# A change to a kernel

A Trainium2 kernel in Tile for eight cores. Each change is traced through the code before it is run; then its result is given, and at the end why.

## The inputs

From the reference program:

~~~python
kernel_name = 'mk_decoder_preln_d1_seqx_r4_0ad0e3'
~~~

The reference program's inputs, by name, type and shape, before any split over the cores:

~~~text
x: bfloat16 [8, 512, 256]
ctx_512: bfloat16 [8, 512, 128]
L0_attn_W_qkv: bfloat16 [768, 256]
L0_attn_b_qkv: bfloat16 [768]
L0_attn_W_out: bfloat16 [256, 256]
L0_attn_b_out: bfloat16 [256]
L0_xattn_Wk: bfloat16 [256, 256]
L0_xattn_bk: bfloat16 [256]
L0_xattn_Wq: bfloat16 [256, 256]
L0_xattn_bq: bfloat16 [256]
L0_xattn_Wv: bfloat16 [256, 256]
L0_xattn_bv: bfloat16 [256]
L0_xattn_Wck: bfloat16 [128, 256]
L0_xattn_bck: bfloat16 [256]
L0_xattn_Wcq: bfloat16 [256, 256]
L0_xattn_bcq: bfloat16 [256]
L0_xattn_Wcv: bfloat16 [128, 256]
L0_xattn_bcv: bfloat16 [256]
L0_xattn_Wp: bfloat16 [256, 256]
L0_xattn_bp: bfloat16 [256]
L0_ffn_Wg: bfloat16 [256, 16]
L0_ffn_w1: bfloat16 [16, 256, 1024]
L0_ffn_w2: bfloat16 [16, 1024, 256]
~~~

## The kernel

This version passes the check below. Parts that the changes do not touch are left out, as marked.

~~~python
import numpy as np
import ml_dtypes
import concourse.bass as bass
import concourse.tile as tile
from concourse import mybir
from concourse.libnrt import PhysicalAddress, get_dma_mask_from_physical, logical_to_physical_core_id
F32 = mybir.dt.float32
F16 = mybir.dt.float16
BF = mybir.dt.bfloat16
I32 = mybir.dt.int32
ALU = mybir.AluOpType
ACTF = mybir.ActivationFunctionType
AX = mybir.AxisListType
PSUM = bass.MemoryType.PSUM
NH = 16
BLK = 64
NOV = 7
NSLOT = NH * BLK + NOV * BLK
NPAIR = 12
CAP = 256
NRES = 13
LO, HI = 1e-30, 1e30
def input_shard_spec():
    ax = ("core_a", "core_b", "hbm")
    return {"x": (ax, None, None), "ctx_512": (ax, None, None)}
# ... lines 26 to 54 left out
    par = (p[:, None] // 16 % 2 == np.arange(2)[None, :]).astype(np.float32)
# ... lines 56 to 74 left out
def kernel(tc, ins, outs):
    nc = tc.nc
    out = outs[0]
    V, S, G, T = nc.vector, nc.scalar, nc.gpsimd, nc.tensor
# ... lines 79 to 86 left out
    W = lambda n: ins["L0_attn_" + n]
    X = lambda n: ins["L0_xattn_" + n]
# ... lines 89 to 92 left out
    with es:
        pool = lambda name, bufs=1, **k: es.enter_context(tc.tile_pool(name=name, bufs=bufs, **k))
        per = pool("per")
        wp = pool("ffnw")
        x2 = per.tile([128, 4, 256], F32, name="x2")
        xn3 = per.tile([128, 4, 256], F16, name="xn3")
        ohb = per.tile([128, 4, 16], BF, name="ohb")
        gate = per.tile([128, 4], F32, name="gate")
        lg3 = per.tile([128, 16], F32, name="lg3")
        st3 = per.tile([128, 4], F32, name="st3")
        rks = per.tile([128, 5, 16], F32, name="rks")
        slotS = per.tile([128, 4], F32, name="slotS")
        fix3 = per.tile([128, 1], F32, name="fix3")
        nr3 = per.tile([128, 1], F32, name="nr3")
        lall = per.tile([128, 12, 16], F32, name="lall")
        cf = per.tile([128, f32_np.shape[1]], F32, name="cf")
        cba = per.tile([128, 384], BF, name="cba")
        cbb = per.tile([128, 256], BF, name="cbb")
        iota_h = per.tile([128, NSLOT], F16, name="iota_h")
        ch = per.tile([128, h16_np.shape[1]], F16, name="ch")
        low = per.tile([1, 8], F32, name="low")
        mhalf = per.tile([128, 4], F32, name="mhalf")
        cfs = lambda n: cf[:, fo[n][0]:fo[n][1]]
        ident_b, rot_b, upper_b, ones_b = cba[:, 0:128], cba[:, 128:384], cbb[:, 0:128], cbb[:, 128:256]
        ident_h, dup_h = ch[:, 0:128], ch[:, 128:256]
        w1s = wp.tile([128, NRES, 2, 1024], BF, name="w1s")
        psS = pool("psS", bufs=2, space=PSUM)
        dxt = []
        w2s = wp.tile([128, NRES, 8, 256], BF, name="w2s")
        def attention_phase():
            at = contextlib.ExitStack()
            with at:
                ap_ = at.enter_context(tc.tile_pool(name="att", bufs=1))
                wk = at.enter_context(tc.tile_pool(name="wk", bufs=2))
                pp = at.enter_context(tc.tile_pool(name="pp", bufs=6))
                psA = at.enter_context(tc.tile_pool(name="psA", bufs=2, space=PSUM))
                psM = at.enter_context(tc.tile_pool(name="psM", bufs=2, space=PSUM))
                _phase(ap_, wk, pp, psA, psM)
        def _phase(ap_, wk, pp, psA, psM):
            ET = mybir.EngineType
# ... lines 133 to 136 left out
            def mm_ps(shape, dt=F32):
                return psM.tile(shape, dt, name="mm", tag="mm")
            xw_ = ap_.tile([128, 10, 256], BF, name="xw_", tag="sx")
# ... lines 140 to 143 left out
            cs = ap_.tile([128, 512], F32, name="cs", tag="cs")
            nc.scalar.dma_start(out=cs[:], in_=d_cs[:, :])
            nc.sync.dma_start(out=ch[:], in_=d_h16[:, :])
            bv6 = ap_.tile([6, 128], BF, name="bv6", tag="bv6")
            nc.sync.dma_start(out=bv6[:], in_=W("b_qkv")[:].rearrange("(r p) -> r p", p=128))
            bias_bc = ap_.tile([128, 5, 256], BF, name="bias_bc")
            for i, ap in enumerate((W("b_qkv")[512:768], W("b_out")[:])):
                nc.sync.dma_start(out=bias_bc[:, i, :], in_=ap.partition_broadcast(128))
            wout = ap_.tile([128, 2, 256], BF, name="wout", tag="wout")
            nc.sync.dma_start(out=wout[:], in_=W("W_out")[:, :].rearrange("(r p) d -> p r d", p=128))
            ctx_bf = ap_.tile([128, 4, 128], BF, name="ctx_bf", tag="ctx_bf")
            nc.sync.dma_start(out=ctx_bf[:], in_=ins["ctx_512"][0].rearrange("(t p) d -> p t d", p=128))
            bv8 = ap_.tile([8, 128], BF, name="bv8")
# ... lines 157 to 159 left out
            for n in ("Wck", "Wcv", "Wcq", "Wk", "Wq", "Wv", "Wp"):
                k = 1 if n in ("Wck", "Wcv") else 2
                xw[n] = ap_.tile([128, k, 256], BF, name="x" + n)
                nc.sync.dma_start(out=xw[n][:], in_=X(n)[:, :].rearrange("(k p) f -> p k f", p=128))
# ... lines 164 to 167 left out
            wg_b = ap_.tile([128, 2, 16], BF, name="wg_b")
# ... lines 169 to 175 left out
            def ln_stats(src, mv):
                st = wk.tile([128, 6], F32, name="st")
                V.bn_stats(st[:], src)
                V.bn_aggr(mv, st[:])
            def ln_rstd(var, n):
                rs = wk.tile([128, n], F32, name="rs%d" % n)
                G.tensor_scalar_add(rs[:], var, 1e-5)
                rinst[0] = G.tensor_tensor(rs[:], rs[:], mhalf[:, 0:n], op=ALU.pow)
                return rs
            def evac(eng, dst, src):
                if eng is S:
                    S.copy(dst, src)
                else:
                    V.tensor_copy(dst, src)
            def transpose_to(dst, src, ident, dt, eng):
                ps = mm_ps([128, 2, 128], dt)
                for kt in range(2):
                    T.transpose(ps[:, kt, :], src[:, kt * 128:(kt + 1) * 128], ident)
                evac(eng, dst, ps[:])
            qbds = [ap_.tile([128, 16, 128], F16, name="qbd%d" % i) for i in range(3)]
            kT1 = ap_.tile([128, 4, 512], F16, name="kT1")
            qT1 = ap_.tile([128, 4, 512], F16, name="qT1")
            V1 = ap_.tile([128, 4, 16, 17], F16, name="V1")
            wxT = ap_.tile([128, 4096], F16, name="wxT", tag="sh4")
# ... lines 200 to 203 left out
            woT = ap_.tile([128, 2, 256], F16, name="woT")
            x1 = ap_.tile([128, 4, 256], F32, name="x1")
# ... lines 206 to 209 left out
            def warm(n, cols=512):
                for _ in range(n):
                    T.matmul(dps[:, 0:cols], lhsT=qbds[1][:, 0, :], rhs=qbds[1][:, 1:1 + cols // 128, :], start=True, stop=True)
            dps = psA.tile([128, 512], F32, name="av", tag="av")
# ... lines 214 to 216 left out
            mv4 = ap_.tile([128, 4, 2], F32, name="mv4")
            rs4 = []
            for h in range(2):
                sts = [wk.tile([128, 6], F32, name="st") for _ in range(2)]
# ... lines 221 to 224 left out
                rs = wk.tile([128, 2], F32, name="rs2")
# ... lines 226 to 230 left out
            pst = psA.tile([128, 4, 2, 128], F16, name="av", tag="av")
            def xnorm(t):
                V.tensor_scalar(xns[:, t, :], x_bf[:, t, :], mv4[:, t, 0:1], rs4[t // 2][:, t % 2:t % 2 + 1], op0=ALU.subtract, op1=ALU.mult)
            wps = [psS.tile([128, 2, 2, 256], F32, name="s", tag="s") for _ in range(2)]
            def wrot(which, r):
                for kt in range(2):
                    T.matmul(wps[which][:, r, kt], lhsT=wqkv[:, 2 * which + r, kt * 128:(kt + 1) * 128], rhs=rot_b, start=True, stop=True)
            def wevac(eng, which, r):
                evac(eng, wqkT[:, which, :, r * 256:(r + 1) * 256], wps[which][:, r])
            def xnt(h, eng):
                for t in (2 * h, 2 * h + 1):
                    for kt in range(2):
                        T.transpose(pst[:, t, kt, :], xns[:, t, kt * 128:(kt + 1) * 128], ident_h)
                evac(eng, xnT[:, :, h * 256:(h + 1) * 256].rearrange("p k (t q) -> p k t q", t=2), pst[:, 2 * h:2 * h + 2].rearrange("p t k q -> p k t q"))
            for t in range(4):
                xnorm(t)
# ... lines 247 to 252 left out
            bcol = ap_.tile([128, 6], BF, name="bcol")
# ... lines 254 to 261 left out
            bext = ap_.tile([128, 2, 4], F32, name="bext")
            S.copy(bext[:], bext_ps[:])
            xnt(1, V)
            G.memset(qbds[2][:], 0.0)
            def wtrans(dst, src, base, eng):
                ps = mm_ps([128, 2, 256], BF)
                for kt in range(2):
                    for r in range(2):
                        T.transpose(ps[:, kt, r * 128:(r + 1) * 128], src[:, base + r, kt * 128:(kt + 1) * 128], ident_b)
                evac(eng, dst, ps[:])
            qas = {}
            def projq(g, c0, c1):
                ps = mm_ps([128, c1 - c0])
                for kt in range(2):
                    T.matmul(ps[:], lhsT=wqkT[:, 0, kt, g * 128:(g + 1) * 128], rhs=xnT[:, kt, c0:c1], start=kt == 0, stop=kt == 1)
                qas[g] = wk.tile([128, 512], F16, name="qa")
                V.scalar_tensor_tensor(qas[g][:, c0:c1], ps[:], bext[:, 0, g:g + 1], cs[:, c0:c1], op0=ALU.add, op1=ALU.mult)
            def projk(g):
                ps = mm_ps([128, 512])
                for kt in range(2):
                    T.matmul(ps[:], lhsT=wqkT[:, 1, kt, g * 128:(g + 1) * 128], rhs=xnT[:, kt, :], start=kt == 0, stop=kt == 1)
                V.scalar_tensor_tensor(kT1[:, g, :], ps[:], bext[:, 1, g:g + 1], cs[:], op0=ALU.add, op1=ALU.mult)
            def dupq(g, c0, c1):
                ps = mm_ps([128, c1 - c0])
                T.matmul(ps[:], lhsT=dup_h, rhs=qas[g][:, c0:c1], start=True, stop=True)
                S.copy(qT1[:, g, c0:c1], ps[:])
            def projv1(t):
                ps = mm_ps([128, 256])
                for kt in range(2):
                    T.matmul(ps[:], lhsT=xnT[:, kt, t * 128:(t + 1) * 128], rhs=wvT[:, kt, :], start=kt == 0, stop=kt == 1)
                V.tensor_tensor(V1[:, t, :, 0:16], hv(ps[:]), bview(0), op=ALU.add)
            def build1(t, buf, g=None, G_=None):
                b4 = buf[:].rearrange("p (G r a) q -> p G r a q", r=4, a=2)
                for r in range(4):
                    rows = slice(32 * r, 32 * r + 32)
                    if g is not None:
                        V.tensor_copy(b4[rows, g // 2, r, g % 2, :], qT1[rows, g, t * 128:(t + 1) * 128])
                    elif G_ is not None:
                        V.tensor_copy(b4[rows, G_, r, :, :], qT1[rows, 2 * G_:2 * G_ + 2, t * 128:(t + 1) * 128])
                    else:
                        V.tensor_copy(b4[rows, :, r, :, :], qT1[rows, :, t * 128:(t + 1) * 128].rearrange("p (G a) q -> p G a q", a=2))
            def build2(qT, t, buf):
                b4 = buf[:].rearrange("p (G r a) q -> p G r a q", r=4, a=2)
                for r in range(4):
                    rows = slice(32 * r, 32 * r + 32)
                    V.tensor_copy(b4[rows, :, r, :, :], qT[rows, :, :, t * 128:(t + 1) * 128])
            bg = []
            done = set()
            clock = [0]
            eager = [False]
            def step(ent):
                try:
                    d = next(ent[0])
                    ent[1] = clock[0] + (1 if d is None else d)
                except StopIteration:
                    bg.remove(ent)
            def add_bg(gen, delay=1, key=None):
                bg.append([gen, clock[0] + delay, key])
            def pump():
                clock[0] += 1
                for ent in list(bg):
                    if ent[1] <= clock[0]:
                        step(ent)
                        if not eager[0]:
                            return
            def require(key):
                while key not in done:
                    step(([e for e in bg if e[2] == key] or bg)[0])
            def scores(kT, qbd, hpg, causal, t, banks):
                ps = psS.tile([128, 2, 4, 128], F32, name="s", tag="s")
                for b, (h0, g, k) in enumerate(banks):
                    if hpg == 4:
                        q = qbd[:].rearrange("p (G r a) q -> p G r a q", r=4, a=2)[:, g // 2, :, g % 2, :]
                    else:
                        q = qbd[:, h0:h0 + 4, :]
                    T.matmul(ps[:, b], lhsT=kT[:, g, k * 128:(k + 1) * 128], rhs=q, start=True, stop=True)
                P = pp.tile([128, 2, 4, 128], BF, name="P", tag="P")
                S.activation(P[:], ps[:], ACTF.Exp, scale=0.25)
                if causal and banks[0][2] == t:
                    G.affine_select(out=P[:], in_=P[:], pattern=[[0, 8], [1, 128]], compare_op=ALU.is_ge, fill=0.0, base=0, channel_multiplier=-1)
                return P
            def av(P, Vx, acc, banks, first, last):
                for b, (h0, g, k) in enumerate(banks):
                    for r in range(4):
                        T.matmul(acc[:, h0 + r, :], lhsT=P[:, b, r, :], rhs=Vx[:, k, h0 + r, :], start=first and b == 0 and r == 0, stop=last and b == len(banks) - 1 and r == 3, skip_group_check=True)
            pend = []
            def flush(now):
                while True:
                    due = [e for e in pend if e[0] <= now]
                    if not due:
                        return
                    e = min(due, key=lambda x: x[0])
                    pend.remove(e)
                    e[1]()
            def attention(kT, qbd, Vx, t, hpg, causal, idx, finish, hook, pre, lag=2):
                acc = psA.tile([128, 16, 17], F32, name="av", tag="av")
                nk = t + 1 if causal else 4
                if hpg == 4:
                    us = [[(4 * g, g, k), (4 * g, g, k + 1)] for g in range(4) for k in range(0, nk, 2)]
                else:
                    us = [[(8 * g, g, k), (8 * g + 4, g, k)] for k in reversed(range(nk)) for g in range(2)]
                issued = [0]
                for i, banks in enumerate(us):
                    pre(i)
                    P = scores(kT, qbd, hpg, causal, t, banks)
                    flush(clock[0])
                    def go(P=P, banks=banks):
                        issued[0] += 1
                        if idx == 11 and issued[0] == len(us):
                            dxt.append(psS.tile([128, 2, 512], F32, name="s", tag="s"))
                            fill_queue(range(3))
                            disp(2)
                        av(P, Vx, acc, banks, issued[0] == 1, issued[0] == len(us))
                        if issued[0] == len(us):
                            add_bg(finish(acc, idx), 3, "xp%d" % idx)
                    pend.append((clock[0] + (5 if causal and banks[0][2] == t else lag), go))
                    if i == hook[0]:
                        hook[1]()
                    pump()
            def normalise(acc, idx, dst):
                rec = wk.tile([128, 16, 1], F32, name="rec")
                V.reciprocal(rec[:], acc[:, :, 16:17])
                V.tensor_copy(lall[:, idx, :], acc[:, :, 16])
                V.tensor_tensor(dst, acc[:, :, 0:16], rec[:].to_broadcast([128, 16, 16]), op=ALU.mult)
            def out_proj(o, w, dst, res):
                oT = wk.tile([128, 2, 128], F16, name="oT")
                transpose_to(oT[:], o, ident_h, F16, V)
                yield 2
                ps = mm_ps([128, 256])
                for kt in range(2):
                    T.matmul(ps[:], lhsT=oT[:, kt, :], rhs=w[:, kt, :], start=kt == 0, stop=kt == 1)
                V.tensor_tensor(dst, ps[:], res, op=ALU.add)
            kTT = ap_.tile([128, 2, 2, 512], F16, name="kTT")
            VV = ap_.tile([128, 4, 32, 17], F16, name="VV", tag="sx")
            kT2, kTc, V2, VC = kTT[:, 0], kTT[:, 1], VV[:, :, 0:16, :], VV[:, :, 16:32, :]
            b8 = ap_.tile([128, 8], F32, name="b8")
            bm = ap_.tile([128, 2, 8], F32, name="bm")
            def prelude():
                with tc.issue_after(last_pow.ins):
                    for t in range(4):
                        G.tensor_tensor(xb[:, t, :], x_bf[:, t, :], bias_bc[:, 1, :], op=ALU.add)
                    G.iota(iota_h[:], pattern=[[1, NSLOT]], base=1, channel_multiplier=0, allow_small_or_imprecise_dtypes=True)
                    G.memset(VC[:, :, :, 16:17], 1.0)
                    G.memset(V2[:, :, :, 16:17], 1.0)
                wtrans(woT[:], wout, 0, V)
                yield
                ps = mm_ps([128, 8], BF)
                T.transpose(ps[:], bv8[:], ident_b[:8, :8])
                V.tensor_copy(b8[:], ps[:])
                for a in range(2):
                    V.tensor_scalar(bm[:, a, :], b8[:], cfs("par")[:, a:a + 1], None, op0=ALU.mult)
            def context():
                cT = ap_.tile([128, 4, 128], BF, name="cT")
                ps = mm_ps([128, 4, 128], BF)
                for t in range(4):
                    T.transpose(ps[:, t, :], ctx_bf[:, t, :], ident_b)
                V.tensor_copy(cT[:], ps[:])
                yield
                for g in range(2):
                    ps = mm_ps([128, 512])
                    T.matmul(ps[:], lhsT=xw["Wck"][:, 0, g * 128:(g + 1) * 128], rhs=cT[:], start=True, stop=True)
                    V.tensor_scalar_add(kTc[:, g, :], ps[:], b8[:, g:g + 1])
                    yield
                for t in range(4):
                    ps = mm_ps([128, 256])
                    T.matmul(ps[:], lhsT=cT[:, t, :], rhs=xw["Wcv"][:, 0, :], start=True, stop=True)
                    V.tensor_tensor(VC[:, t, :, 0:16], hv(ps[:]), bview(3), op=ALU.add)
                    if t < 3:
                        yield
                done.add("ctx")
            qTT = ap_.tile([128, 2, 2, 2, 512], F16, name="qTT", tag="sh4")
            qT2, qTc = qTT[:, 0], qTT[:, 1]
            x1b = x2
            def tl(a, t):
                return a[:, t] if isinstance(t, int) else a[:, bass.ds(t, 1)].squeeze(1)
            def tok(t):
                return slice(t * 128, (t + 1) * 128) if isinstance(t, int) else bass.ds(t * 128, 128)
            rsx = ap_.tile([128, 3], F32, name="rsx")
            def xproj(t):
                mv = wk.tile([128, 2], F32, name="mv")
                ln_stats(tl(x1, t), mv[:])
                rs = ln_rstd(mv[:, 1:2], 1)
                if isinstance(t, int) and t == 3:
                    G.tensor_copy(rsx[:, 0:1], rs[:])
                    G.tensor_scalar(rsx[:, 1:2], rs[:], -1.0 / 256, None, op0=ALU.mult)
                    G.tensor_scalar(rsx[:, 2:3], mv[:, 1:2], 1e-5, rs[:], op0=ALU.add, op1=ALU.mult)
                yield 1
                xn = wk.tile([128, 256], F16, name="xn")
                V.tensor_scalar(xn[:], tl(x1, t), mv[:, 0:1], rs[:], op0=ALU.subtract, op1=ALU.mult)
                G.tensor_tensor(tl(x1b, t), tl(x1, t), bias_bc[:, 4, :], op=ALU.add)
                yield 4
                xT = wk.tile([128, 2, 128], F16, name="xT")
                transpose_to(xT[:], xn[:], ident_h, F16, V)
                yield 3
                for dst, n, bi in ((kT2, "Wk", 4), (qT2, "Wq", 6), (qTc, "Wcq", 2)):
                    ps = mm_ps([128, 2, 128])
                    for g in range(2):
                        for kt in range(2):
                            T.matmul(ps[:, g, :], lhsT=xw[n][:, kt, g * 128:(g + 1) * 128], rhs=xT[:, kt, :], start=kt == 0, stop=kt == 1)
                    if n == "Wk":
                        V.tensor_tensor(dst[:, :, tok(t)], ps[:], b8[:, bi:bi + 2].unsqueeze(2).to_broadcast([128, 2, 128]), op=ALU.add)
                    else:
                        for a in range(2):
                            V.scalar_tensor_tensor(dst[:, :, a, tok(t)], ps[:], cfs("par")[:, a:a + 1], bm[:, a, bi:bi + 2].unsqueeze(2).to_broadcast([128, 2, 128]), op0=ALU.mult, op1=ALU.add)
                    yield
                ps = mm_ps([128, 256])
                for kt in range(2):
                    T.matmul(ps[:], lhsT=xT[:, kt, :], rhs=xw["Wv"][:, kt, :], start=kt == 0, stop=kt == 1)
                V.tensor_tensor(tl(V2, t)[:, :, 0:16], hv(ps[:]), bview(2), op=ALU.add)
                if isinstance(t, int):
                    done.add("xp%d" % t)
            def finish1(t):
                def f(acc, idx):
                    o = wk.tile([128, 256], F16, name="o")
                    normalise(acc, idx, hv(o[:]))
                    def g():
                        yield from out_proj(o[:], woT, x1[:, t, :], xb[:, t, :])
                        yield from xproj(t)
                    return g()
                return f
            wg32 = ap_.tile([128, 2, 16], F32, name="wg32")
            wgc = ap_.tile([128, 2, 16], F32, name="wgc")
            wpg = ap_.tile([128, 3, 2, 16], BF, name="wpg")
            def gate_weights():
                G.tensor_copy(wg32[:], wg_b[:])
                ps = mm_ps([128, 16])
                for kt in range(2):
                    T.matmul(ps[:], lhsT=cfs("ones"), rhs=wg32[:, kt, :], start=kt == 0, stop=kt == 1)
                V.scalar_tensor_tensor(wgc[:], ps[:].unsqueeze(1).to_broadcast([128, 2, 16]), -1.0 / 256, wg32[:], op0=ALU.mult, op1=ALU.add)
                yield 2
                ps = mm_ps([128, 2, 256], BF)
                for kt in range(2):
                    for ot in range(2):
                        T.transpose(ps[:, ot, kt * 128:(kt + 1) * 128], xw["Wp"][:, kt, ot * 128:(ot + 1) * 128], ident_b)
                wpT = ap_.tile([128, 2, 256], F32, name="wpT", tag="cs")
                V.tensor_copy(wpT[:], ps[:])
                yield 2
                ps = mm_ps([128, 2, 16])
                for kt in range(2):
                    for ot in range(2):
                        T.matmul(ps[:, kt, :], lhsT=wpT[:, ot, kt * 128:(kt + 1) * 128], rhs=wgc[:, ot, :], start=ot == 0, stop=ot == 1)
                res = ap_.tile([128, 2, 16], F32, name="wpres")
                V.tensor_copy(res[:], ps[:])
                for i in range(3):
                    V.tensor_copy(wpg[:, i], res[:])
                    if i < 2:
                        V.tensor_tensor(res[:], res[:], wpg[:, i], op=ALU.subtract)
            def gate_tail(t, lg, nm, mv, rs):
                V.tensor_scalar(tl(xn3, t), tl(x2, t), mv, rs, op0=ALU.subtract, op1=ALU.mult)
                nr = wk.tile([128, 1], F32, name="nr")
                V.tensor_tensor(nr[:], nm, rs, op=ALU.mult)
                ex = wk.tile([128, 16], F32, name="ex")
                sm = wk.tile([128, 1], F32, name="sm")
                S.activation(ex[:], lg, ACTF.Exp, bias=nr[:], scale=rs, accum_out=sm[:])
                V.reciprocal((gate[:, t:t + 1] if isinstance(t, int) else gate[:, bass.ds(t, 1)]), sm[:])
            def gating(t, lg_t=None, st_t=None):
                xfT = wk.tile([128, 2, 128], F32, name="xfT")
                src = tl(x2, t)
                if not isinstance(t, int):
                    held = wk.tile([128, 256], F32, name="ok")
                    G.tensor_copy(held[:], src)
                    src = held[:]
                transpose_to(xfT[:], src, cfs("ident"), F32, V)
                if lg_t is None:
                    lg_t = wk.tile([128, 16], F32, name="lg")
                    st_t = wk.tile([128, 4], F32, name="st4")
# ... lines 528 to 530 left out
                G.tensor_tensor(rs, rs, mhalf[:, 0:1], op=ALU.pow)
                yield 2
                ps = mm_ps([128, 16])
                for kt in range(2):
# ... lines 535 to 537 left out
                eq = wk.tile([128, 16], F32, name="eq")
                V.tensor_scalar(eq[:], lg, nm, 0.0, op0=ALU.add, op1=ALU.is_ge)
                V.scalar_tensor_tensor(eq[:], eq[:], -100.0, cfs("eidx"), op0=ALU.mult, op1=ALU.add)
                mi = wk.tile([128, 1], F32, name="mi")
                V.tensor_reduce(mi[:], eq[:], axis=AX.X, op=ALU.min)
                V.tensor_scalar(tl(ohb, t), eq[:], mi[:], None, op0=ALU.is_equal)
                yield 2
                gate_tail(t, lg, nm, mv[:, 0:1], rs)
            ok_ = {}
            def finishk(t):
                def f(acc, idx):
                    if t == 3:
                        o = wk.tile([128, 256], F16, name="y")
                        normalise(acc, idx, hv(o[:]))
                        return early(o)
                    ok_[t] = wk.tile([128, 256], F32, name="ok")
                    normalise(acc, idx, hv(ok_[t][:]))
                    return iter(())
                return f
            def check_sums(src, n):
                ok = wk.tile([128, n, 16], F32, name="ok%d" % n)
                V.tensor_scalar(ok[:], src, LO, None, op0=ALU.is_ge)
                V.scalar_tensor_tensor(ok[:], src, HI, ok[:], op0=ALU.is_le, op1=ALU.mult)
                okm = wk.tile([128, 1], F32, name="okm%d" % n)
                V.tensor_reduce(okm[:], ok[:], axis=AX.XY, op=ALU.min)
                return okm
            def early_logits():
                xfT = wk.tile([128, 2, 128], F32, name="xfT")
                transpose_to(xfT[:], x1b[:, 3, :], cfs("ident"), F32, V)
                yield 2
                ps = mm_ps([128, 16])
                for kt in range(2):
                    T.matmul(ps[:], lhsT=xfT[:, kt, :], rhs=wgc[:, kt, :], start=kt == 0, stop=kt == 1)
                lgpre = wk.tile([128, 16], F32, name="lg")
                V.tensor_copy(lgpre[:], ps[:])
                ok_["pre"] = lgpre
            def add_logits(oT, stop):
                for kt in range(2):
                    for i in range(3):
                        T.matmul(ok_["lg"][:], lhsT=oT[:, kt, :], rhs=wpg[:, i, kt, :], start=False, stop=stop and kt == 1 and i == 2, skip_group_check=True)
            def early(o):
                ok_["okm"] = check_sums(lall[:, 0:11, :], 11)
                oT = wk.tile([128, 2, 128], F16, name="oT")
                transpose_to(oT[:], o[:], ident_h, F16, V)
                yield 2
                lgp = psA.tile([128, 16], F32, name="av", tag="av")
                ok_["lg"] = lgp
                T.matmul(lgp[:], lhsT=cfs("ident"), rhs=ok_["pre"][:], start=True, stop=False, skip_group_check=True)
                add_logits(oT, False)
                ps = mm_ps([128, 256])
# ... lines 588 to 590 left out
            def finishc(t):
                def f(acc, idx):
# ... lines 593 to 595 left out
                    oc = wk.tile([128, 256], F32, name="oc")
                    normalise(acc, idx, hv(oc[:]))
                    y = wk.tile([128, 256], F16, name="y")
                    V.tensor_tensor(y[:], ok_[t][:], oc[:], op=ALU.add)
                    def g():
                        yield from out_proj(y[:], xw["Wp"], x2[:, t, :], x1b[:, t, :])
                        yield 2
                        yield from gating(t)
                        if t == 2:
                            yield from route012()
                    return g()
                return f
            oh_ = {}
            lt = ap_.tile([128, 3, 16], F32, name="lt")
            rke = ap_.tile([128, 3, 16], F32, name="rke")
            def sum_mm(out, lhsT, rhs, **k):
                T.matmul(out, lhsT=lhsT, rhs=rhs, skip_group_check=True, **k)
            def route012():
                yield 1
                rk = mm_ps([128, 3, 16])
                sum_mm(rk[:], upper_b, ohb[:, 0:3, :], start=True, stop=False)
                for u in range(2):
                    sum_mm(rk[:, u + 1:3, :], ones_b, ohb[:, u:u + 1, :].to_broadcast([128, 2 - u, 16]), start=False, stop=u == 1)
                V.tensor_copy(rks[:, 0:3, :], rk[:])
                V.scalar_tensor_tensor(lt[:], rk[:], float(BLK), ohb[:, 0:3, :], op0=ALU.is_lt, op1=ALU.mult)
                V.tensor_tensor(rke[:], rk[:], cfs("e64").unsqueeze(1).to_broadcast([128, 3, 16]), op=ALU.add)
                V.tensor_tensor(lt[:], lt[:], rke[:], op=ALU.mult)
                V.tensor_reduce(slotS[:, 0:3], lt[:], axis=AX.X, op=ALU.add)
                yield 1
                for t in range(3):
                    oh_[t] = pp.tile([128, 1024], BF, name="P", tag="P")
                    V.tensor_scalar(oh_[t][:], iota_h[:, 0:1024], slotS[:, t:t + 1], None, op0=ALU.is_equal)
            dq = []
            def disp(n):
                for _ in range(n):
                    c, kt, t = dq.pop(0)
                    sum_mm(dxt[kt][:, c, :], xn3[:, t, kt * 128:(kt + 1) * 128], oh_[t][:, c * 512:(c + 1) * 512], start=t == 0, stop=t == 3)
            def fill_queue(ts):
                dq.extend((c, kt, t) for kt in range(2) for c in range(2) for t in ts)
            def rank3_first(rk):
                for u in range(3):
                    sum_mm(rk[:], ones_b, ohb[:, u:u + 1, :].to_broadcast([128, 3, 16]), start=u == 0, stop=False)
                sum_mm(rk[:, 0, :], cfs("ident"), cfs("e64"), start=False, stop=False)
            def rank3_last(rk):
                sum_mm(rk[:, 0:2, :], upper_b, ohb[:, 3:4, :].to_broadcast([128, 2, 16]), start=False, stop=False)
                sum_mm(rk[:, 2, :], ones_b, ohb[:, 3, :], start=False, stop=True)
            def slot3_first(rk):
                V.scalar_tensor_tensor(lt[:, 0, :], rk[:, 1, :], float(BLK), ohb[:, 3, :], op0=ALU.is_lt, op1=ALU.mult)
            def slot3_last(rk):
                V.scalar_tensor_tensor(rke[:, 0, :], rk[:, 0, :], 1.0, lt[:, 0, :], op0=ALU.mult, op1=ALU.mult, accum_out=slotS[:, 3:4])
                oh_[3] = pp.tile([128, 1024], BF, name="P", tag="P")
                for c in range(2):
                    V.tensor_scalar(oh_[3][:, c * 512:(c + 1) * 512], iota_h[:, c * 512:(c + 1) * 512], slotS[:, 3:4], None, op0=ALU.is_equal)
            bufs = {}
            seq = [("a", t) for t in range(4)]
            for t in range(4):
                seq += [("k", t), ("c", t)]
            def prep(j):
                if j >= len(seq):
                    return
                kind, t = seq[j]
                bufs[j] = qbds[j % 3]
                if kind == "a":
                    build1(t, bufs[j])
                else:
                    require("xp%d" % t)
                    if kind == "c" and t == 0:
                        require("ctx")
                    build2(qTc if kind == "c" else qT2, t, bufs[j])
            bufs[0] = qbds[0]
            bufs[1] = qbds[1]
            def first(g):
                dupq(g, 0, 128)
                build1(0, bufs[0], g)
            def rest(g):
                projq(g, 128, 512)
                dupq(g, 128, 512)
# ... lines 673 to 682 left out
            def group(g):
                projq(g, 0, 128)
                projk(g)
                first(g)
            steps = {
# ... lines 688 to 692 left out
                (0, 6): [lambda: projq(0, 128, 512), lambda: projq(1, 128, 512)],
                (0, 7): [lambda: dupq(0, 128, 512), lambda: dupq(1, 128, 512), lambda: build1(1, bufs[1], None, 0), lambda: projq(2, 128, 512)],
                (1, 1): [lambda: dupq(2, 128, 512), lambda: projq(3, 128, 512)],
                (1, 2): [lambda: dupq(3, 128, 512), lambda: build1(1, bufs[1], None, 1), lambda: add_bg(prelude(), 0)],
                (1, 4): [lambda: add_bg(context(), 0, "ctx")],
                (4, 0): [lambda: add_bg(gate_weights(), 4)],
                (10, 0): [lambda: add_bg(early_logits(), 2)],
                (11, 0): [lambda: eager.__setitem__(0, True)],
            }
            def pre(j):
                def f(i):
                    for g in steps.get((j, i), ()):
                        g()
                return f
            hook_at = {0: 99, 1: 4, 2: 4, 3: 6, 5: 5, 7: 5, 9: 5}
            for j, (kind, t) in enumerate(seq):
                hook = (hook_at.get(j, 1), lambda j=j: prep(j + 1))
                if kind == "a":
                    attention(kT1, bufs[j], V1, t, 4, False, j, finish1(t), hook, pre(j), 4 if j == 0 else 2)
                elif kind == "c":
                    attention(kTc, bufs[j], VC, t, 8, False, j, finishc(t), hook, pre(j))
                else:
                    attention(kT2, bufs[j], V2, t, 8, True, j, finishk(t), hook, pre(j))
            with tc.manual_schedule(engines={ET.DVE}):
                flush(1 << 30)
# ... lines 718 to 720 left out
                dxt.append(psS.tile([128, 2, 512], F32, name="s", tag="s"))
                okm_a = ok_["okm"]
                rec = wk.tile([128, 16, 1], F32, name="rec")
                V.reciprocal(rec[:], acc[:, :, 16:17])
                y = wk.tile([128, 256], F16, name="y")
                V.tensor_tensor(hv(y[:]), acc[:, :, 0:16], rec[:].to_broadcast([128, 16, 16]), op=ALU.mult)
                disp(3)
                oT = wk.tile([128, 2, 128], F16, name="oT")
# ... lines 729 to 738 left out
                rk = psA.tile([128, 3, 16], F32, name="av", tag="av")
# ... lines 740 to 742 left out
                eq = wk.tile([128, 16], F32, name="eq")
                cum = wk.tile([128, 16], F32, name="cum")
                okb = wk.tile([128, 16], F32, name="okb")
                okm_b = wk.tile([128, 1], F32, name="okm1")
                bad = wk.tile([1, 1], I32, name="bad")
# ... lines 748 to 750 left out
                V.tensor_scalar(okb[:], lall[:, 11, :], LO, None, op0=ALU.is_ge)
                V.tensor_tensor_scan(cum[:], cfs("one16"), eq[:], 0.0, op0=ALU.mult, op1=ALU.add)
                V.scalar_tensor_tensor(okb[:], lall[:, 11, :], HI, okb[:], op0=ALU.is_le, op1=ALU.mult)
                V.scalar_tensor_tensor(ohb[:, 3, :], cum[:], 1.0, eq[:], op0=ALU.is_equal, op1=ALU.mult)
                V.tensor_reduce(okm_b[:], okb[:], axis=AX.X, op=ALU.min)
                xs = wk.tile([128, 2], F32, name="xs")
# ... lines 757 to 762 left out
                for i, okm in enumerate((okm_a, okm_b)):
                    T.matmul(fl[:], lhsT=okm[:], rhs=cfs("ones")[:, 0:1], start=i == 0, stop=i == 1)
                st = wk.tile([128, 6], F32, name="st")
                V.bn_stats(st[:], x2[:, 3, :])
# ... lines 767 to 780 left out
            def exact_heads(sp, t, kT, qT, Vx, n, sh, mask, madd, dst):
                with tc.For_i(0, n) as h:
                    g = bass.ds((h >> sh).with_bounds(min_val=0, max_val=(n >> sh) - 1), 1)
                    q = (qT[:, g, tok(t)] if sh == 2 else qT[:, g, bass.ds((h & 1).with_bounds(min_val=0, max_val=1), 1), tok(t)].squeeze(1)).squeeze(1)
                    qm = ap_.tile([128, 128], F16, name="qm", tag="bv6")
                    G.tensor_scalar(qm[:], q, mask[:, bass.ds(h, 1)], None, op0=ALU.mult)
# ... lines 787 to 789 left out
                    if madd is not None:
                        src = ap_.tile([128, 512], F32, name="sc", tag="cs")
                        V.scalar_tensor_tensor(src[:], madd[:, bass.ds(384 - t * 128, 512)], cfs("flag")[:, bass.ds(h, 1)], sp_[:], op0=ALU.mult, op1=ALU.add)
                    nm = sp.tile([128, 1], F32, name="snm")
                    V.tensor_reduce(nm[:], src[:], axis=AX.X, op=ALU.max, negate=True)
                    S.mul(nm[:], nm[:], 0.25)
                    P = pp.tile([128, 512], F16, name="sP", tag="P")
# ... lines 797 to 800 left out
                    PT = pp.tile([128, 4, 128], F16, name="sPT", tag="P")
                    S.copy(PT[:], pt[:])
                    acc = psA.tile([128, 17], F32, name="av", tag="av")
                    for k in range(4):
                        T.matmul(acc[:], lhsT=PT[:, k, :], rhs=Vx[:, k, bass.ds(h, 1), :].squeeze(1), start=k == 0, stop=k == 3)
                    rec = sp.tile([128, 1], F32, name="srec")
                    V.reciprocal(rec[:], acc[:, 16:17])
                    V.tensor_scalar(dst[:, bass.ds(h, 1), :].squeeze(1), acc[:, 0:16], rec[:], None, op0=ALU.mult)
            with tc.If(rbad != 0):
                with tc.tile_pool(name="safe", bufs=1) as sp:
                    for t in range(4):
                        xr = wk.tile([128, 256], BF, name="xr", tag="xn")
                        nc.sync.dma_start(out=xr[:], in_=ins["x"][0, t * 128:(t + 1) * 128, :])
                        G.tensor_tensor(x1[:, t, :], xr[:], bias_bc[:, 1, :], op=ALU.add)
                    madd = sp.tile([128, 896], BF, name="madd")
                    G.memset(madd[:], 0.0)
                    G.affine_select(out=madd[:], in_=madd[:], pattern=[[-1, 896]], compare_op=ALU.is_ge, fill=-1.0e30, base=384, channel_multiplier=1)
                    so = ap_.tile([128, 32, 16], F16, name="so", tag="wout")
                    flat = lambda a: a.rearrange("p h d -> p (h d)")
                    with tc.For_i(0, 4) as t:
                        exact_heads(sp, t, kT1, qT1, V1, 16, 2, cfs("mask4"), None, so)
                        for _ in out_proj(flat(so[:, 0:16, :]), woT, tl(x1, t), tl(x1, t)):
                            pass
                        for _ in xproj(t):
                            pass
                    with tc.For_i(0, 4) as t:
                        exact_heads(sp, t, kTT[:].rearrange("p s g c -> p (s g) c"), qTT[:].rearrange("p s g a c -> p (s g) a c"), VV, 32, 3, cfs("mask8"), madd, so)
                        y = wk.tile([128, 256], F16, name="y")
                        V.tensor_tensor(y[:], flat(so[:, 0:16, :]), flat(so[:, 16:32, :]), op=ALU.add)
# ... lines 830 to 837 left out
                    rk = psA.tile([128, 3, 16], F32, name="av", tag="av")
# ... lines 839 to 852 left out
        with contextlib.ExitStack() as mo:
            tw = dict(reuse_waits="tile")
            mp = mo.enter_context(tc.tile_pool(name="moe", bufs=1, **tw))
            m2 = mo.enter_context(tc.tile_pool(name="moe2", bufs=3, **tw))
            ovp = mo.enter_context(tc.tile_pool(name="ovp", bufs=4, **tw))
            psR = mo.enter_context(tc.tile_pool(name="psR", bufs=2, space=PSUM, **tw))
            psO = mo.enter_context(tc.tile_pool(name="psO", bufs=1, space=PSUM, **tw))
            nlate = NH - NRES
            late = mp.tile([128, nlate, 2, 2048], BF, name="late", tag="lr")
            lates = [late[:, i] for i in range(nlate)]
            def load_late():
                G.memset(late[:, :, :, 0:1], 0.0)
                for i in range(nlate):
                    nc.sync.dma_start(out=lates[i][:, 0, :].rearrange("p (k f) -> p k f", k=2), in_=w1d[NRES + i].rearrange("(k p) f -> p k f", p=128))
                    nc.sync.dma_start(out=lates[i][:, 1, :].rearrange("p (k f) -> p k f", k=8), in_=w2d[NRES + i].rearrange("(k p) f -> p k f", p=128))
            rank4, cnt = rks[:, 0:4, :], rks[:, 4, :]
            bc = lambda a: a.unsqueeze(1).to_broadcast([128, 4, 16])
            allc = mp.tile([1, 8, 16], F32, name="allc")
            groups = [list(range(8))]
            def exchange_counts():
                with tc.collective(replica_groups=groups, shared_outs=[allc[:]], sems=1) as cc:
                    cc.remote_dma_broadcast_einops(allc[:], rks[0:1, 4, :], remote_sem=cc.sems[0], repeat="R p f -> S p R f")
                    cc.wait_inc(cc.sems[0], 16, acquire=[allc[:]])
            XT = mp.tile([128, 2, NH * BLK + 5 * BLK], F16, name="XT")
            oneh = mp.tile([128, 4, 4 * BLK], BF, name="oneh")
            spare = mp.tile([128, 768], BF, name="spare")
            def dispatch(c0, c1, slot):
                n = c1 - c0
                for t in range(4):
                    V.tensor_scalar(oneh[:, t, :n], iota_h[:, c0:c1], slot[:, t:t + 1], None, op0=ALU.is_equal)
                for kt in range(2):
                    ps = psR.tile([128, 512], F32, name="d", tag="r")
                    for t in range(4):
                        T.matmul(ps[:, :n], lhsT=xn3[:, t, kt * 128:(kt + 1) * 128], rhs=oneh[:, t, :n], start=t == 0, stop=t == 3)
                    if kt == 0:
                        S.copy(XT[:, kt, c0:c1], ps[:, :n])
                    else:
                        V.tensor_copy(XT[:, kt, c0:c1], ps[:, :n])
            OV0, OV1 = NH * BLK, (NH + 4) * BLK
            ovw = {}
            def load_overflow(k):
                ek = nc.sync.value_load(eki[0:1, k:k + 1], min_val=0, max_val=15)
                a = ovp.tile([128, 2, 1024], BF, name="ov1")
                b = ovp.tile([128, 8, 256], BF, name="ov2")
                nc.sync.dma_start(out=a[:], in_=w1d[bass.ds(ek, 1)].rearrange("o (k p) f -> p (o k) f", p=128))
                nc.sync.dma_start(out=b[:], in_=w2d[bass.ds(ek, 1)].rearrange("o (k p) f -> p (o k) f", p=128))
                ovw[k] = (a, b)
            def slot_cols(slot, name, eng):
                sbc = mp.tile([128, 4, 128], F16, name="sbc" + name)
                eng.tensor_copy(sbc[:], slot[:].unsqueeze(2).to_broadcast([128, 4, 128]))
                return sbc
            def slot_rows(sbc, name):
                ps = psR.tile([128, 4, 128], F32, name="sr", tag="r")
                for t in range(4):
                    T.matmul(ps[:, t, :], lhsT=sbc[:, t, :], rhs=ident_h, start=True, stop=True)
                srow = mp.tile([128, 512], F16, name="srow" + name)
                S.copy(srow[:], ps[:].rearrange("p a b -> p (a b)"))
                return srow
            base = mp.tile([128, 16], F32, name="base")
            valid = mp.tile([128, 4, 16], F32, name="valid")
            gv = mp.tile([128, 4], F32, name="gv")
            eki = mp.tile([128, NOV + 1], I32, name="eki")
            slotO = mp.tile([128, 4], F32, name="slotO")
            srows = {}
            def earlier_counts():
                counts_bcast()
                overflow_slots()
            def counts_bcast():
                base1 = mp.tile([1, 8, 16], F32, name="base1")
                V.tensor_tensor(base1[:], allc[:], low[:].unsqueeze(2).to_broadcast([1, 8, 16]), op=ALU.mult)
                psb = psR.tile([128, 8, 16], F32, name="pb", tag="r")
                T.matmul(psb[:], lhsT=cfs("ones")[0:1, :], rhs=base1[:], start=True, stop=True)
                V.tensor_reduce(base[:], psb[:].rearrange("p c e -> p e c"), axis=AX.X, op=ALU.add)
            def overflow_slots():
                keep = mp.tile([128, 16], F32, name="keep")
                V.tensor_scalar(keep[:], base[:], -1.0, float(CAP), op0=ALU.mult, op1=ALU.add)
                V.tensor_tensor(keep[:], keep[:], cnt, op=ALU.min)
                t3 = mp.tile([128, 16, 3], F32, name="t3")
                V.tensor_tensor(t3[:], keep[:].unsqueeze(2).to_broadcast([128, 16, 3]), cfs("thr").unsqueeze(1).to_broadcast([128, 16, 3]), op=ALU.is_gt)
                nb = mp.tile([128, 16], F32, name="nb")
                V.tensor_reduce(nb[:], t3[:], axis=AX.X, op=ALU.add)
                inc = mp.tile([128, 16], F32, name="inc")
                V.tensor_tensor_scan(inc[:], cfs("one16"), nb[:], 0.0, op0=ALU.mult, op1=ALU.add)
                k7 = mp.tile([128, NOV, 16], F32, name="k7")
                V.tensor_tensor(k7[:], inc[:].unsqueeze(1).to_broadcast([128, NOV, 16]), cfs("kk").unsqueeze(2).to_broadcast([128, NOV, 16]), op=ALU.is_le)
                ekf = mp.tile([128, NOV + 1], F32, name="ekf")
# ... lines 939 to 943 left out
                dd = mp.tile([128, 16], F32, name="dd")
                V.tensor_tensor(dd[:], inc[:], nb[:], op=ALU.subtract)
                V.tensor_scalar(dd[:], dd[:], float(BLK), float(NH * BLK - BLK + 1), op0=ALU.mult, op1=ALU.add)
                gr = mp.tile([128, 4, 16], F32, name="gr")
# ... lines 948 to 950 left out
                so = mp.tile([128, 4, 16], F32, name="so")
# ... lines 952 to 956 left out
            def overflow_dispatch():
                srows[1] = slot_rows(slot_cols(slotO, "O", V), "O")
                dispatch(OV0, OV1, slotO)
            def first_rows():
                srows[0] = slot_rows(sbc, "S")
            accs = [psO.tile([128, 2, 256], F32, name="acc%d" % i) for i in range(2)]
            def wts(blk):
                if NRES <= blk < NH:
                    l = lates[blk - NRES]
                    return l[:, 0, :].rearrange("p (k f) -> p k f", k=2), l[:, 1, :].rearrange("p (k f) -> p k f", k=8)
                if blk < NH:
                    return w1s[:, blk], w2s[:, blk]
                return ovw[blk - NH]
            def hidden(p):
                blks = [2 * p, 2 * p + 1]
                hT = m2.tile([128, 8, 2, BLK], BF, name="hT")
                hp = psS.tile([128, 8, 2, BLK], F32, name="s", tag="s")
                for j, blk in enumerate(blks):
                    a, _ = wts(blk)
                    for ft in range(8):
                        for kt in range(2):
                            T.matmul(hp[:, ft, j, :], lhsT=a[:, kt, ft * 128:(ft + 1) * 128], rhs=XT[:, kt, blk * BLK:(blk + 1) * BLK], start=kt == 0, stop=kt == 1)
                nb_ = len(blks)
                S.activation(hT[:, :, 0:nb_, :], hp[:, :, 0:nb_, :], ACTF.Relu)
                return blks, hT
            def second(p, blks, hT, own=False):
                yp = psR.tile([128, 256], F32, name="yp", tag="r")
# ... lines 984 to 990 left out
                else:
                    y, gm = m2.tile([128, 256], BF, name="ysb"), m2.tile([128, 512], BF, name="gm")
                V.tensor_copy(y[:rows], yp[:rows])
                V.tensor_scalar(gm[:], srows[int(p >= NH // 2)][:], cfs("pidx")[:, p:p + 1], None, op0=ALU.is_equal)
                return rows, y, gm
            def combine(p, rows, y, gm, last=False):
                for t in range(4):
                    T.matmul(accs[t // 2][:, t % 2, :], lhsT=gm[:rows, t * 128:(t + 1) * 128], rhs=y[:rows], start=p == 0 and t % 2 == 0, stop=last, skip_group_check=True)
# ... lines 999 to 1013 left out
            def single(i):
# ... lines 1015 to 1017 left out
                a = ovp.tile([128, 2, 1024], BF, name="ov1")
                b = ovp.tile([128, 8, 256], BF, name="ov2")
# ... lines 1020 to 1023 left out
                hp = psS.tile([128, 8, 2, BLK], F32, name="s", tag="s")
# ... lines 1025 to 1029 left out
                hp = psS.tile([128, 8, BLK], F32, name="s", tag="s")
# ... lines 1031 to 1033 left out
                hT = m2.tile([128, 8, BLK], BF, name="hT", tag="hT")
                S.activation(hT[:], hp[:], ACTF.Relu)
                yp = psS.tile([BLK, 256], F32, name="s", tag="s")
# ... lines 1037 to 1043 left out
            with tc.manual_schedule(engines={mybir.EngineType.DVE, mybir.EngineType.Activation}):
# ... lines 1045 to 1050 left out
                sm = mp.tile([128, 1], F32, name="sm3")
                ex = mp.tile([128, 16], F32, name="ex3")
# ... lines 1053 to 1064 left out
            osb = mp.tile([128, 4, 256], BF, name="osb")
            for t in range(4):
                V.scalar_tensor_tensor(osb[:, t, :], accs[t // 2][:, t % 2, :], gv[:, t:t + 1], x2[:, t, :], op0=ALU.mult, op1=ALU.add)
            recv = mp.tile([128, 4, 8, 256], BF, name="recv", tag="lr")
# ... lines 1069 to 1095 left out
~~~

## The check

Each version is built for the chip and then run in the instruction-level simulator with its race detector on. The run must end, and the outputs must be finite and agree with the reference within bounds. A version can fail by a data race, a semaphore race, a deadlock, NaN or inf, wrong values, a read of memory that it has not written, or a refusal by the build. The simulator fills memory that was never written with NaN and refuses most reads of bytes that still belong to an earlier tile. Tile gives a tile its slot at its first write; tiles of one tag take their slots in the order in which the code first writes them, while other ready work may be reordered; a deadlock over slots is found when the kernel is built.

## Change 1, to the kernel above

~~~diff
--- before.py
+++ after.py
@@ -274,7 +274,7 @@
                 ps = mm_ps([128, c1 - c0])
                 for kt in range(2):
                     T.matmul(ps[:], lhsT=wqkT[:, 0, kt, g * 128:(g + 1) * 128], rhs=xnT[:, kt, c0:c1], start=kt == 0, stop=kt == 1)
-                qas[g] = wk.tile([128, 512], F16, name="qa")
+                qas[g] = wk.tile([128, 512], F16, name="qa", tag="qa")
                 V.scalar_tensor_tensor(qas[g][:, c0:c1], ps[:], bext[:, 0, g:g + 1], cs[:, c0:c1], op0=ALU.add, op1=ALU.mult)
             def projk(g):
                 ps = mm_ps([128, 512])
@@ -300,11 +300,11 @@
                         V.tensor_copy(b4[rows, G_, r, :, :], qT1[rows, 2 * G_:2 * G_ + 2, t * 128:(t + 1) * 128])
                     else:
                         V.tensor_copy(b4[rows, :, r, :, :], qT1[rows, :, t * 128:(t + 1) * 128].rearrange("p (G a) q -> p G a q", a=2))
-            def build2(qT, t, buf):
+            def build2(eng, qT, t, buf):
                 b4 = buf[:].rearrange("p (G r a) q -> p G r a q", r=4, a=2)
                 for r in range(4):
                     rows = slice(32 * r, 32 * r + 32)
-                    V.tensor_copy(b4[rows, :, r, :, :], qT[rows, :, :, t * 128:(t + 1) * 128])
+                    eng.tensor_copy(b4[rows, :, r, :, :], qT[rows, :, :, t * 128:(t + 1) * 128])
             bg = []
             done = set()
             clock = [0]
@@ -395,7 +395,6 @@
             VV = ap_.tile([128, 4, 32, 17], F16, name="VV", tag="sx")
             kT2, kTc, V2, VC = kTT[:, 0], kTT[:, 1], VV[:, :, 0:16, :], VV[:, :, 16:32, :]
             b8 = ap_.tile([128, 8], F32, name="b8")
-            bm = ap_.tile([128, 2, 8], F32, name="bm")
             def prelude():
                 with tc.issue_after(last_pow.ins):
                     for t in range(4):
@@ -408,8 +407,6 @@
                 ps = mm_ps([128, 8], BF)
                 T.transpose(ps[:], bv8[:], ident_b[:8, :8])
                 V.tensor_copy(b8[:], ps[:])
-                for a in range(2):
-                    V.tensor_scalar(bm[:, a, :], b8[:], cfs("par")[:, a:a + 1], None, op0=ALU.mult)
             def context():
                 cT = ap_.tile([128, 4, 128], BF, name="cT")
                 ps = mm_ps([128, 4, 128], BF)
@@ -453,6 +450,7 @@
                 xT = wk.tile([128, 2, 128], F16, name="xT")
                 transpose_to(xT[:], xn[:], ident_h, F16, V)
                 yield 3
+                qq = wk.tile([128, 2, 2, 128], F16, name="qq", tag="qa")
                 for dst, n, bi in ((kT2, "Wk", 4), (qT2, "Wq", 6), (qTc, "Wcq", 2)):
                     ps = mm_ps([128, 2, 128])
                     for g in range(2):
@@ -461,9 +459,13 @@
                     if n == "Wk":
                         V.tensor_tensor(dst[:, :, tok(t)], ps[:], b8[:, bi:bi + 2].unsqueeze(2).to_broadcast([128, 2, 128]), op=ALU.add)
                     else:
-                        for a in range(2):
-                            V.scalar_tensor_tensor(dst[:, :, a, tok(t)], ps[:], cfs("par")[:, a:a + 1], bm[:, a, bi:bi + 2].unsqueeze(2).to_broadcast([128, 2, 128]), op0=ALU.mult, op1=ALU.add)
-                    yield
+                        V.tensor_tensor(qq[:, n == "Wcq"], ps[:], b8[:, bi:bi + 2].unsqueeze(2).to_broadcast([128, 2, 128]), op=ALU.add)
+                    if n != "Wcq":
+                        yield
+                for a in range(2):
+                    V.tensor_scalar(qTT[:, :, :, a, tok(t)], qq[:], cfs("par")[:, a:a + 1], None, op0=ALU.mult)
+                    if a == 0:
+                        yield
                 ps = mm_ps([128, 256])
                 for kt in range(2):
                     T.matmul(ps[:], lhsT=xT[:, kt, :], rhs=xw["Wv"][:, kt, :], start=kt == 0, stop=kt == 1)
@@ -498,6 +500,8 @@
                 yield 2
                 ps = mm_ps([128, 2, 16])
                 for kt in range(2):
+                    if kt:
+                        yield
                     for ot in range(2):
                         T.matmul(ps[:, kt, :], lhsT=wpT[:, ot, kt * 128:(kt + 1) * 128], rhs=wgc[:, ot, :], start=ot == 0, stop=ot == 1)
                 res = ap_.tile([128, 2, 16], F32, name="wpres")
@@ -661,7 +665,7 @@
                     require("xp%d" % t)
                     if kind == "c" and t == 0:
                         require("ctx")
-                    build2(qTc if kind == "c" else qT2, t, bufs[j])
+                    build2(G if kind == "k" and t else V, qTc if kind == "c" else qT2, t, bufs[j])
             bufs[0] = qbds[0]
             bufs[1] = qbds[1]
             def first(g):
@@ -704,7 +708,7 @@
                     for g in steps.get((j, i), ()):
                         g()
                 return f
-            hook_at = {0: 99, 1: 4, 2: 4, 3: 6, 5: 5, 7: 5, 9: 5}
+            hook_at = {0: 99, 1: 4, 2: 4, 3: 6, 5: 4, 7: 2, 9: 2}
             for j, (kind, t) in enumerate(seq):
                 hook = (hook_at.get(j, 1), lambda j=j: prep(j + 1))
                 if kind == "a":
~~~

### Trace

1. The hunks in order.
 - `qas[g]` gains `tag="qa"` in `wk` (2 buffers), 512 F16 = 1024 bytes a partition.
 - `build2` takes an engine; it reads `qTT` and writes `qbds`.
 - `bm` and its two DVE writes in `prelude` are removed.
 - `xproj` gains `qq` [128,2,2,128] F16, tag "qa". The Wq and Wcq results go from PSUM to `qq`, then two `tensor_scalar` write `qTT`; the yields move.
 - `gate_weights` yields between kt 0 and kt 1 of one PSUM tile, tag "mm".
 - `prep` selects G for kind "k" with t ≥ 1.
 - `hook_at` entries 5, 7, 9 become 4, 2, 2.

2. Shapes and values of the new `xproj`. `qTT` is [128, s, g, a, 512], so `qTT[:, :, :, a, tok(t)]` is [128,2,2,128], equal to `qq`. Index 0 of `qq` is Wq and `qT2 = qTT[:, 0]`; index 1 is Wcq and `qTc = qTT[:, 1]`. The subscript `n == "Wcq"` is a Python bool, and bool is an int subclass, so it selects 0 or 1 if the index follows the normal integer protocol. Old value: `ps*par + b8*par`; new value: `(ps + b8)` rounded to F16, times par. The constant `par` is `(p // 16 % 2 == a)`, so 0 or 1, and a 0/1 factor commutes with the rounding. Biases use `bi` 6 and 2, as `bm` did. The values agree.

3. Operand legality. The add takes `ps` from PSUM and a broadcast of `b8` from SBUF: one PSUM tensor input, which the Trainium skill's PSUM page allows for VectorE, and the output is in SBUF. The multiply has one SBUF tensor and a [128,1] F32 pointer scalar, both starting at partition 0. Its output has three free dimensions, with s stride 2048, g stride 1024 and unit last step. For the dynamic `t` the offset is `bass.ds(t * 128, 128)`, as the removed write already used.

4. Who writes `qq` before it is read? The Wq trip fills half 0 and yields; the Wcq trip fills half 1 without a yield, and only then does a = 0 read all of `qq`. After one yield a = 1 reads it, then the Wv matmul is traced, then `done.add`. Yields in this part: after Wk, after Wq, after a = 0, which is three, as before. Both parity halves of `qTT` are traced before "xp" is done, so `require` still covers `build2`. The removed `bm` has no remaining printed reader.

5. Can tag "qa" run out? The last `qas` reader is `dupq(3, 128, 512)` at step (1,2), clock 10. Attention 0 has 8 units, its last unit at clock 7 with lag 4 finishes at 11, and xp0 starts at 14; so every `qas` write and read is traced before the first `qq`. Among several `xproj` generators, each `qq` lives from the Wq trip to a = 1. The same generator's `xT`, also `wk` with two buffers, is written before that and read by Wv after it. Three overlapping `qq` would need three overlapping `xT`, whose life spans the same steps as before. By clocks, xp1 starts at 20, xp2 at 28 and xp3 at 36, and a generator inside the `qq` part yields 1 each time and stands first in `bg` among these. At most two overlap. The slot size is unchanged at 1024 bytes.

6. Tag "sh4": `qTT` takes over `wxT`'s slot at its first write, which is now the a = 0 multiply, later than the old Wq write. That cannot precede a release that the old write had to respect. `qq` does not depend on that slot.

7. `build2` on GpSimd. The copies are SBUF to SBUF, F16, rows 32r to 32r+31, with output and input on the same partitions; no PSUM is involved. j = 6, 8, 10 use `qbds[0]`, `qbds[2]`, `qbds[1]`. The Trainium skill's GPSIMD page warns that consecutive Pool instructions do not order different cores when one reads what another core wrote. Here the source `qTT` is written by DVE, not Pool, and the reader of `qbds` is PE. Both are cross-engine dependences on tiles for which semaphores are generated. The earlier `G.memset(qbds[2][:], 0.0)` writes the same partitions as the copies, so each core overwrites its own rows in order. Zero blocks off the diagonal stay untouched because the block index is still `r`. DVE in a two-port mode may block Pool; that costs time only.

8. Does an earlier hook force something not ready? Units per attention are 8,8,8,8,2,8,4,8,6,8,8,8, so the start clocks are 0, 8, 16, 24, 32, 34, 42, 46, 54, 60, 68, 76. The hooks fall at 34+4 = 38 for xp1, 46+2 = 48 for xp2, 60+2 = 62 for xp3. The finishing `go` of attention 1, 2, 3 runs at 17, 25, 33, so each entry is in `bg` or done by then, and `require` cannot index an empty list. The uncontended ends are about 33, 41 and 49, so little is forced. The buffer written at 48 is `qbds[2]`, last read by attention 5's scores, all traced; at 62 it is `qbds[1]`, last read by attention 7. At 38 it is `qbds[0]`, last read by attention 3. The write-after-read goes through the tile history.

9. The extra yield in `gate_weights`. The PSUM tile holds kt 0 while other generators may take "mm" tiles. Each of those is allocated, written and read inside one step, so a second slot serves them. By hand: gate_weights is added at 32 and xp3 at 33, so it stands ahead of xp3; kt 0 runs near 44 and kt 1 at the next pump. The kt 1 matmul needs only `wpT` and `wgc`, not any later "mm" tile, so no cycle arises. Its `start` clears has_written bits over the bank, not the finished kt 0 data, by the PSUM page. The copy into `res` still follows both columns, and `early_logits`, added at attention 10, comes far later.

10. The recovery loop runs `xproj` with a dynamic `t`: `qq` is allocated, filled and fully read in the same iteration, and the surrounding loop drains every yield. The left-out lines of `exact_heads` and `early` cannot be checked; the printed ones use `qTT` in the same layout.

11. No fault stands. The riskiest new access is the Pool copy of `qT2` into a rotating `qbds` buffer; `require("xp%d" % t)` before `build2`, with both multiplies traced ahead of `done.add`, closes it. The small remainder is the bool subscript and hidden lines. The forecast is a pass.

Verdict before the run: it passes the check (chance of passing: 88 in 100).

### Result

The version passed the check.

## Why change 1 passed

A near version was refused by the build:

~~~text
ValueError: Not enough space for pool "safe" with 1.8125 kb per partition, max_allocated=0 in MemoryType.SB. There was 0.96875 kb per partition left
Pool allocated at kernel.py:931
~~~

From that version to this one:

~~~diff
--- before.py
+++ after.py
@@ -275,5 +275,5 @@
                 for kt in range(2):
                     T.matmul(ps[:], lhsT=wqkT[:, 0, kt, g * 128:(g + 1) * 128], rhs=xnT[:, kt, c0:c1], start=kt == 0, stop=kt == 1)
-                qas[g] = wk.tile([128, 512], F16, name="qa")
+                qas[g] = wk.tile([128, 512], F16, name="qa", tag="qa")
                 V.scalar_tensor_tensor(qas[g][:, c0:c1], ps[:], bext[:, 0, g:g + 1], cs[:, c0:c1], op0=ALU.add, op1=ALU.mult)
             def projk(g):
@@ -451,5 +451,5 @@
                 transpose_to(xT[:], xn[:], ident_h, F16, V)
                 yield 3
-                qq = wk.tile([128, 2, 2, 128], F16, name="qq")
+                qq = wk.tile([128, 2, 2, 128], F16, name="qq", tag="qa")
                 for dst, n, bi in ((kT2, "Wk", 4), (qT2, "Wq", 6), (qTc, "Wcq", 2)):
                     ps = mm_ps([128, 2, 128])
~~~

The tightest point is SBUF space, not ordering. `qq` is [128, 2, 2, 128] F16: 2·2·128·2 = 1024 bytes a partition, and `wk` has `bufs=2`, so a tag of its own costs 2048 bytes.

In the near version `qq` had only `name="qq"` and so its own slots. The message says pool "safe" needs 1.8125 kb with 0.96875 kb left. "safe" holds at least `madd`, 896 BF = 1792 bytes, and is opened inside `tc.If(rbad != 0)` while `wk` is still live. The shortage is 0.84375 kb.

With `tag="qa"` on both `qas[g]` and `qq`, the two tiles share the two slots. `qas[g]` is 512 F16, also 1024 bytes, so the maximum for the tag does not grow. The 2 kb returned make 2.96875 kb left against 1.8125 kb; the 64 bytes of the removed `bm` are already in these figures, since both versions lack it.

Sharing is sound because the last `qas` reader, `dupq(3, 128, 512)` at step (1, 2), is written before the first `xproj`, and each `qq` is filled by Wq and Wcq before the two `V.tensor_scalar` read it.

The deciding rule, that tiles of one tag share `bufs` slots sized to the largest, comes from Tile; the limit comes from the message.

On a chip. No chip run of this version is shown, and a pass in the simulator leaves that open.

The trace in hindsight. The forecast was right. Step 5 decided it in part: it put every `qas` access before the first `qq` and noted "The slot size is unchanged at 1024 bytes". It treated the tag as a question of slot lifetime and did not say that a separate tag would cost 2048 bytes, which is what the build refused.

The start clocks of step 8 hold. The causal calls use hpg 8, so `us` has 2·nk units: 2, 4, 6, 8; the sequence is 8,8,8,8,2,8,4,8,6,8,8,8, and the starts sum to 0, 8, 16, 24, 32, 34, 42, 46, 54, 60, 68, 76. Step 7 is false in "so each core overwrites its own rows in order": the Q7 cores of a Pool compute instruction are counted from the start partition of its operand, so cores 0 and 1 make each copy at rows 32r, while the memset over 128 partitions gave those rows to cores 2r and 2r+1. The order holds for another reason: DVE builds `qbds[2]` for attentions 2 and 5 and PE reads it in between, and the Pool copy for attention 8 waits for those reads.

Steps 2 and 10 left the bool subscript and hidden lines open; the pass settles the subscript.

To carry over. When a change adds a tile to a double-buffered pool in a nearly full kernel, count its bytes times `bufs` against the pools opened later, including those inside a recovery arm, and check whether it reuses a tag whose tiles are already dead.
